# A change to a kernel

A Trainium2 kernel in Tile for eight cores. Each change is traced through the code before it is run; then its result is given, and at the end why.

## The inputs

From the reference program:

~~~python
kernel_name = 'mk_recurrent_d1_jaxref_r4_b4a310'
~~~

The reference program's inputs, by name, type and shape, before any split over the cores:

~~~text
L0_attn_x: bfloat16 [8, 512, 512]
L0_attn_Wq: bfloat16 [512, 512]
L0_attn_Wk: bfloat16 [512, 512]
L0_attn_Wv: bfloat16 [512, 512]
L0_attn_Wo: bfloat16 [512, 512]
L0_ffn_w_fc: bfloat16 [2048, 512]
L0_ffn_w_proj: bfloat16 [512, 2048]
~~~

## The kernel

This version passes the check below. Parts that the changes do not touch are left out, as marked.

~~~python
import math
import ml_dtypes
import numpy as np
from concourse import bass, mybir
from concourse.libnrt import PhysicalAddress, get_dma_mask_from_physical, logical_to_physical_core_id
BF = mybir.dt.bfloat16
F32 = mybir.dt.float32
ALU = mybir.AluOpType
ACTF = mybir.ActivationFunctionType
AX = mybir.AxisListType
CORES = ("core_a", "core_b", "hbm")
def input_shard_spec():
    return {
        "L0_attn_x": (CORES, None, None),
        "L0_attn_Wk": (("core_a", "core_b"), "hbm"),
        "L0_attn_Wv": (CORES, None),
        "L0_attn_Wo": (CORES, None),
        "L0_ffn_w_fc": (CORES, None),
        "L0_ffn_w_proj": (None, CORES),
    }
def _consts():
    p = np.arange(128)
    t = np.arange(512)
    j = (p % 32) // 2
    inv = np.exp(-math.log(10000.0) * (2.0 * j) / 32.0)
    ang = t[None, :] * inv[:, None]
    sign = np.where(p % 2 == 0, -1.0, 1.0)[:, None]
    table = np.concatenate([np.cos(ang), np.sin(ang) * sign], axis=1)
    return np.eye(128).astype(ml_dtypes.bfloat16), table.astype(ml_dtypes.bfloat16)
def kernel(tc, ins, outs):
    nc = tc.nc
    out = outs[0]
    S = 512
    ET = mybir.EngineType
# ... lines 35 to 41 left out
    with (
# ... lines 43 to 45 left out
        tc.tile_pool(name="rows", bufs=1, space=bass.MemoryType.DRAM) as rows,
# ... lines 47 to 49 left out
    ):
        ident = big.tile([128, 128], BF, name="ident")
        x_sb = big.tile([128, 4, S], BF, name="x_sb")
        wq_sb = big.tile([128, 4, 512], BF, name="wq_sb")
        wk_sb = big.tile([128, 256], BF, name="wk_sb")
        allK = big.tile([128, 8, 2, 128], BF, name="allK")
        vo_sb = big.tile([128, 512], BF, name="vo_sb")
        allVO = big.tile([128, 8, 4, 128], BF, name="allVO")
        fc_sb = big.tile([128, 2, 512], BF, name="fc_sb")
        pj_sb = big.tile([128, 4, 256], BF, name="pj_sb")
        cst = big.tile([128, 1024], BF, name="cst")
        cos = cst[:, 0:512]
        sin = cst[:, 512:1024]
        safe = big.tile([128, 8, 64], BF, name="safe")
        part_all = big.tile([128, 8, 2], F32, name="part_all")
        allF = big.tile([128, 8, 1024], BF, name="allF")
        allP = big.tile([128, 8, 1028], BF, name="allP")
        ev = [big.tile([128, 8, 512], BF, name="ev%d" % i) for i in range(2)]
        evn = [big.tile([128, 4, 512], BF, name="evn%d" % i) for i in range(2)]
        evh = [big.tile([128, 4, 256], BF, name="evh%d" % i) for i in range(4)]
# ... lines 70 to 83 left out
        zero = big.tile([128, 128], BF, name="zero")
        nc.gpsimd.memset(zero[:], 0.0)
        mhalf = big.tile([128, 4], F32, name="mhalf")
        nc.gpsimd.memset(mhalf[:], -0.5)
        ones_f = big.tile([128, 128], F32, name="ones_f")
        nc.gpsimd.memset(ones_f[:], 1.0)
        ones_b = big.tile([128, 128], BF, name="ones_b")
        nc.gpsimd.memset(ones_b[:], 1.0)
        v_sb = big.tile([128, 4, 16, 33], BF, name="v_sb")
# ... lines 93 to 102 left out
        ):
            sems = cc.sems
            def gather(k, dst, src):
                inc = cc.remote_dma_broadcast_einops(dst, src, remote_sem=sems[k], repeat="R p f -> S p R f")
                cc.wait_inc(sems[k], inc, acquire=[dst])
            stats = big.tile([128, 4, 6], F32, name="stats")
            mv = big.tile([128, 4, 2], F32, name="mv")
            ve2 = big.tile([128, 4], F32, name="ve2")
            rstd2 = big.tile([128, 4], F32, name="rstd2")
            ve1 = big.tile([128, 4], F32, name="ve1")
            rstd1 = big.tile([128, 4], F32, name="rstd1")
            cfac = big.tile([128, 4], F32, name="cfac")
            xf = big.tile([128, 4, S], BF, name="xf")
            xfT = big.tile([128, 4, S], BF, name="xfT")
            wTq = big.tile([128, 4, 512], BF, name="wTq")
            def ln_stats(tt):
                nc.vector.bn_stats(stats[:, tt, :], x_sb[:, tt, :])
            def ln_moments(tt):
                nc.vector.bn_aggr(mv[:, tt, :], stats[:, tt, :])
            def ln_scale(a, b):
                nc.vector.tensor_scalar(ve2[:, a:b], mv[:, a:b, 1], 1.0 + 1e-6, 1e-11, ALU.mult, ALU.add)
                nc.gpsimd.tensor_tensor(rstd2[:, a:b], ve2[:, a:b], mhalf[:, a:b], ALU.pow)
            def ln_apply(tt):
                nc.vector.tensor_scalar(xf[:, tt, :], x_sb[:, tt, :], mv[:, tt, 0:1], rstd2[:, tt : tt + 1], ALU.subtract, ALU.mult)
            def xf_transpose(tt, pt):
                for ic in range(4):
                    nc.tensor.transpose(pt[:, ic, :], xf[:, tt, ic * 128 : (ic + 1) * 128], ident[:])
            def w_transpose(src, half):
                pt = ps_mm.tile([128, 4, 256], BF, name="m%d" % half)
                for o in range(2):
                    for ic in range(4):
                        nc.tensor.transpose(pt[:, ic, o * 128 : (o + 1) * 128], src[:, half * 2 + o, ic * 128 : (ic + 1) * 128], ident[:])
                return pt
            def tok(tt):
                return slice(tt * 128, (tt + 1) * 128)
            def split(col, name):
                hi = big.tile([128, 4], BF, name=name + "_hi")
                lo = big.tile([128, 4], BF, name=name + "_lo")
                nc.vector.tensor_copy(hi[:], col[:])
                nc.vector.tensor_tensor(lo[:], col[:], hi[:], ALU.subtract)
                return hi, lo
            def row_broadcast(ps, parts):
                for k in range(4):
                    for j, part_k in enumerate(parts):
                        nc.tensor.matmul(ps[:, k * 128 : (k + 1) * 128], part_k[:, k : k + 1].to_broadcast([128, 128]), ident[:], start=j == 0, stop=j == 1)
            warm = ps_s.tile([128, 2, 512], F32, name="s")
# ... lines 149 to 168 left out
            def rope_cos(raw):
                qc = work.tile([128, 2, 512], BF, name="qc")
                for k in range(2):
                    nc.gpsimd.tensor_tensor(qc[:, k, :], raw[:, k, :], cosc[:], ALU.mult)
                return qc
            swap = [i ^ 1 for i in range(32)]
            def rope_sin(w, c0, raw, qc):
                sh = pp.tile([128, 2, 512], BF, name="pe")
                nc.vector.stream_shuffle(sh[:].rearrange("p a b -> p (a b)").bitcast(F32), raw[:].rearrange("p a b -> p (a b)").bitcast(F32), swap)
                qs = pp.tile([128, 2, 512], BF, name="pe")
                for k in range(2):
                    nc.vector.tensor_tensor(qs[:, k, :], sh[:, k, :], sinc[:], ALU.mult)
                nc.vector.tensor_tensor(qkT[:, w, c0 : c0 + 2, :], qc[:], qs[:], ALU.add)
            tot = big.tile([128, 2], F32, name="tot")
            gam = big.tile([128, 2], F32, name="gam")
            thr = big.tile([128, 2], F32, name="thr")
            nthr = big.tile([128, 2], F32, name="nthr")
            mineF = big.tile([128, 1024], BF, name="mineF")
            mineP = big.tile([128, 1028], BF, name="mineP")
            def thresholds():
                nc.vector.tensor_reduce(tot[:], part_all[:].rearrange("p r f -> p f r"), AX.X, ALU.add)
                nc.vector.tensor_scalar(nthr[:], tot[:], -0.5 / 1048576.0, -0.5e-6, ALU.mult, ALU.add)
                nc.vector.tensor_scalar(thr[:], tot[:], 0.5 / 1048576.0, 0.5e-6, ALU.mult, ALU.add)
                nc.vector.tensor_scalar(gam[:], tot[:], 1.0 / 1048576.0, None, ALU.mult)
            def ternary(t, k):
                neg = work.tile([128, 1024], BF, name="scr")
                pos = work.tile([128, 1024], BF, name="scr")
                nc.vector.tensor_scalar(neg[:], fpT[:, k, :], nthr[:, k : k + 1], None, ALU.is_lt)
                nc.vector.tensor_scalar(pos[:], fpT[:, k, :], thr[:, k : k + 1], None, ALU.is_gt)
                nc.vector.tensor_tensor(t, pos[:], neg[:], ALU.subtract)
            def values_of(tt):
                ps = ps_mm.tile([128, 512], F32, name="m%d" % (tt % 2))
                for ic in range(4):
                    nc.tensor.matmul(ps[:], xfT[:, ic, tok(tt)], allVO[:, :, ic, 0:64], start=ic == 0, stop=ic == 3)
                nc.scalar.activation(v_sb[:, tt, :, 0:32], ps[:].rearrange("p (h d) -> p h d", h=16), ACTF.Copy, scale=cfac[:, tt : tt + 1])
            def qk(w, c0, banks=None):
                ps = [b[:] for b in banks] if banks else ps_s.tile([128, 2, 512], F32, name="s")
# ... lines 206 to 211 left out
                raw = work.tile([128, 2, 512], BF, name="raw", bufs=3)
# ... lines 213 to 218 left out
            def run(gen):
                for raw in gen:
                    pass
                return raw
            qkT = big.tile([128, 2, 4, S], BF, name="qkT")
            part = big.tile([128, 2], F32, name="part")
            mineK = big.tile([128, 256], BF, name="mineK")
            mineVO = big.tile([128, 512], BF, name="mineVO")
            partm = big.tile([128, 2], F32, name="partm")
            fpT = big.tile([128, 2, 1024], BF, name="fpT")
            cosc = big.tile([128, 512], BF, name="cosc")
            sinc = big.tile([128, 512], BF, name="sinc")
            wqa = w_transpose(wq_sb, 0)
            nc.scalar.copy(wTq[:, :, 0:128], wqa[:, :, 0:128])
            kp = ps_av.tile([128, 2, 128], BF, name="av")
# ... lines 234 to 238 left out
            xp = [ps_av.tile([128, 4, 128], BF, name="av")]
            xf_transpose(0, xp[0])
            nc.scalar.copy(xfT[:, :, tok(0)], xp[0][:])
            xp.append(ps_av.tile([128, 4, 128], BF, name="av"))
            xf_transpose(1, xp[1])
            nc.scalar.copy(xfT[:, :, tok(1)], xp[1][:])
            xp.append(ps_s.tile([128, 4, 128], BF, name="s"))
            rawT = ps_s.tile([128, 2, 1024], BF, name="s")
# ... lines 247 to 251 left out
            xp.append(ps_av.tile([128, 4, 128], BF, name="av"))
# ... lines 253 to 259 left out
            vop = ps_av.tile([128, 4, 128], BF, name="av")
# ... lines 261 to 265 left out
            scr = work.tile([128, 1024], BF, name="scr")
# ... lines 267 to 271 left out
            cb = ps_av.tile([128, 512], F32, name="av")
            row_broadcast(cb, cparts)
            gp = ps_av.tile([128, 512], F32, name="av")
# ... lines 275 to 280 left out
            raw_q1 = run(qk(0, 2, [ps_mm.tile([128, 512], F32, name="m%d" % k) for k in range(2)]))
# ... lines 282 to 299 left out
            hT = big.tile([128, 16, S], BF, name="hT")
            sums = {}
            def up(r):
                ps = ps_s.tile([128, 2, 512], F32, name="s")
# ... lines 304 to 317 left out
            def hidden_sum(r):
                h1 = work.tile([128, S], BF, name="h1", bufs=3)
                nc.gpsimd.tensor_tensor(h1[:], hT[:, 2 * r, :], hT[:, 2 * r + 1, :], ALU.add)
                sums[r][0] = h1
            def hidden_square(r):
                sq = work.tile([128, 2, S], BF, name="sq")
                h = hT[:, 2 * r : 2 * r + 2, :]
                nc.vector.tensor_tensor(sq[:], h, h, ALU.mult)
                sums[r][1] = sq
            def hidden_square_sum(r):
                sq = sums[r][1]
                h2 = work.tile([128, S], BF, name="h2", bufs=3)
                nc.vector.tensor_tensor(h2[:], sq[:, 0, :], sq[:, 1, :], ALU.add)
                sums[r][1] = h2
            def hidden_stats(r, ks):
                for k in ks:
                    for tt in range(4):
                        nc.tensor.matmul(st_ps[:, k, tt : tt + 1], sums[r][k][:, tok(tt)], ones_b[:, 0:1], start=False, stop=r == 7, skip_group_check=True)
            for r in range(8):
                up(r)
                if r == 2:
                    rc = ps_mm.tile([128, 4], F32, name="m0")
                    for oc in range(4):
                        for fo in range(2):
                            o = fo * 512 + oc * 128
                            nc.tensor.matmul(rc[:, oc : oc + 1], mineP[:, o : o + 128], ones_b[:, 0:1], start=fo == 0, stop=fo == 1)
                    nc.vector.tensor_copy(mineP[:, 1024:1028], rc[:])
                    gather(2, allP[:], mineP[:])
                    st_ps = ps_av.tile([128, 2, 4], F32, name="av")
                    nc.tensor.matmul(st_ps[:].rearrange("p a b -> p (a b)"), zero[:], zero[:, 0:8], start=True, stop=False, skip_group_check=True)
                if r == 7:
                    hidden_stats(5, (0, 1))
                if r == 5:
                    rcs = big.tile([128, 4], F32, name="rcs")
                    nc.vector.tensor_reduce(rcs[:], allP[:, :, 1024:1028].rearrange("p r f -> p f r"), AX.X, ALU.add)
                    line = rows.tile([4, 128], F32, name="rcs_line")
                    rs = big.tile([128, 512], F32, name="rs")
                    nc.sync.dma_start(out=line[:, :].rearrange("k p -> p k"), in_=rcs[:])
                    nc.sync.dma_start(out=rs[:], in_=line[:, :].rearrange("k p -> (k p)").partition_broadcast(128))
            inv_sqrt = 1.0 / math.sqrt(32.0)
            order = [0, 2, 3, 1]
            groups = {0: [4], 1: [2, 2], 2: [1, 1, 1, 1], 3: [1, 1, 1, 1]}
            units = [(qt, sum(groups[qt][:k]), nh) for qt in order for k, nh in enumerate(groups[qt])]
            rec_all = big.tile([128, 64], F32, name="rec_all")
            first = [sum(nh * 4 for _, _, nh in units[:u]) for u in range(len(units))]
            recs = [rec_all[:, k : k + nh * 4].rearrange("p (a b c) -> p a b c", b=4, c=1) for k, (_, _, nh) in zip(first, units)]
            pes = {}
            gates = {}
            ctxs = {}
            ctxTs = {}
            pos = {}
            nm = big.tile([128, 4], F32, name="nm")
            hs = big.tile([128, 4], F32, name="hs")
            ps_of = {}
            down_ps = {}
            def scores(u):
                qt, c0, nh = units[u]
                n = qt + 1
                ps = [ps_s.tile([128, 2, 512], F32, name="s") for _ in range(2)]
                for ci in range(nh):
                    for kc in range(n):
                        for j in range(4):
                            o = (ci * n + kc) * 128
                            nc.tensor.matmul(
                                ps[j // 2][:, j % 2, o : o + 128],
                                qkT[j * 32 : j * 32 + 32, 1, c0 + ci, tok(kc)],
                                qkT[j * 32 : j * 32 + 32, 0, c0 + ci, tok(qt)],
                                start=True,
                                stop=True,
                            )
                ps_of[u] = ps
            def exps(u, half):
                qt, c0, nh = units[u]
                n = qt + 1
                pe = pp.tile([128, 2, nh, n, 128], BF, name="pe")
                nc.scalar.activation(
                    pe[:].rearrange("p b c k q -> p b (c k q)"), ps_of[u][half][:, :, 0 : nh * n * 128], ACTF.Exp, scale=inv_sqrt
                )
                pes[u, half] = pe
            def causal(u, half):
                qt, c0, nh = units[u]
                pe = pes[u, half]
                nc.gpsimd.affine_select(
                    pe[:, :, :, qt, :], pe[:, :, :, qt, :],
                    pattern=[[0, 2], [0, nh], [1, 128]], compare_op=ALU.is_ge, fill=0.0, base=0, channel_multiplier=-1,
                )
            def values(u, part, half):
# ... lines 405 to 407 left out
                if half == 0:
                    ctxs[u, part] = ps_av.tile([128, nc2, 4, 33], F32, name="av")
                av = ctxs[u, part]
                pe = pes[u, half]
                for j in (2 * half, 2 * half + 1):
                    for ci in range(nc2):
                        h = (c0 + part * 2 + ci) * 4 + j
                        for kc in range(n):
                            nc.tensor.matmul(av[:, ci, j, :], pe[:, j % 2, part * 2 + ci, kc, :], v_sb[:, kc, h, :], start=kc == 0, stop=kc == n - 1)
            def normalise(u, part):
                nc2 = min(units[u][2], 2)
                av = ctxs[u, part]
                ctx = work.tile([128, nc2, 4, 32], BF, name="ctx", bufs=4)
                rec = recs[u][:, part * 2 : part * 2 + nc2]
                nc.vector.reciprocal(rec, av[:, :, :, 32:33])
                nc.vector.tensor_tensor(ctx[:], av[:, :, :, 0:32], rec.to_broadcast([128, nc2, 4, 32]), ALU.mult)
                ctxs[u, part] = ctx
            def flip(u, part):
                nc2 = min(units[u][2], 2)
                ctx = ctxs.pop((u, part))
                ct = ps_av.tile([128, nc2, 128], BF, name="av")
                for ci in range(nc2):
                    nc.tensor.transpose(ct[:, ci, :], ctx[:, ci].rearrange("p a b -> p (a b)"), ident[:])
                ctxTs[u, part] = ct
            def keep(u, part, engine="V"):
                ct = ctxTs[u, part]
                ctxT = work.tile([128, min(units[u][2], 2), 128], BF, name="ctxT", bufs=4)
                if engine == "A":
                    nc.scalar.copy(ctxT[:], ct[:])
                else:
                    nc.vector.tensor_copy(ctxT[:], ct[:])
                ctxTs[u, part] = ctxT
            def wo(u, part, ci):
                qt, c0, nh = units[u]
                ctxT = ctxTs[u, part]
                c = c0 + part * 2 + ci
                if c == 0:
                    pos[qt] = ps_mm.tile([128, 512], F32, name="m1")
                po = pos[qt]
                nc.tensor.matmul(po[:], ctxT[:, ci, :], allVO[:, :, c, 64:128], start=c == 0, stop=c == 3, skip_group_check=True)
            po_half = {}
            down_half = {}
            def half_bank(table, h, bank):
                if h not in table:
                    table[h] = ps_s.tile([128, 2, 512], F32, name="s")[:, 0, 0:256] if h else ps_mm.tile([128, 512], F32, name=bank)[:, 0:256]
                return table[h]
            def wo_last(u, part, ci, h):
                c = units[u][1] + part * 2 + ci
                po = half_bank(po_half, h, "m1")
                nc.tensor.matmul(po, ctxTs[u, part][:, ci, :], allVO[:, h * 4 : h * 4 + 4, c, 64:128], start=c == 0, stop=c == 3)
            def down_last(i, h):
                c = i - 48
                o = (c % 2) * 512 + h * 256
                ps = half_bank(down_half, h, "m0")
                nc.tensor.matmul(ps, hT[:, c, tok(order[3])], allP[:, c // 2, o : o + 256], start=c == 0, stop=c == 15)
            def down(i):
                k, c = divmod(i, 16)
                qt = order[k]
                if c == 0:
                    down_ps[k] = ps_mm.tile([128, 512], F32, name="m0")
                nc.tensor.matmul(down_ps[k][:], hT[:, c, tok(qt)], allP[:, c // 2, (c % 2) * 512 : (c % 2) * 512 + 512], start=c == 0, stop=c == 15)
            us, ths, hus = {}, {}, {}
            whole = slice(0, 512)
            def column_half(k):
                return slice(k * 256, k * 256 + 256)
            def once(table, k, dtype, name, bufs=2):
                if k not in table:
                    table[k] = work.tile([128, 512], dtype, name=name, bufs=bufs)
                return table[k]
            def drain(k, cols=whole):
                u = once(us, k, F32, "u")
                qt = order[k]
                ps = down_half[cols.start // 256] if k == 3 else down_ps[k][:, cols]
                nc.vector.scalar_tensor_tensor(u[:, cols], rs[:, cols], nm[:, qt : qt + 1], ps, ALU.mult, ALU.add)
            def squash(k, cols=whole):
                th = once(ths, k, F32, "th")
                nc.scalar.activation(th[:, cols], us[k][:, cols], ACTF.Tanh, scale=hs[:, order[k] : order[k] + 1])
            def halve(k, engine="V", cols=whole):
                hu = once(hus, k, BF, "hu")
                if engine == "A":
                    nc.scalar.activation(hu[:, cols], us[k][:, cols], ACTF.Copy, scale=hs[:, order[k] : order[k] + 1])
                    return
                nc.vector.tensor_scalar(hu[:, cols], us[k][:, cols], hs[:, order[k] : order[k] + 1], None, ALU.mult)
            def gate(k, cols=whole):
                g = once(gates, order[k], BF, "g", 4)
                nc.vector.scalar_tensor_tensor(g[:, cols], ths[k][:, cols], 1.0, hus[k][:, cols], ALU.add, ALU.mult)
            sgs = {}
            def gated(k):
                qt = order[k]
                sgs[k] = work.tile([128, 512], BF, name="sg")
                nc.vector.tensor_tensor(sgs[k][:], pos[qt][:], gates[qt][:], ALU.mult)
            def residual(k, engine="V"):
                qt = order[k]
                sg = sgs[k]
                y = evn[0][:, 0, :] if k == 2 else work.tile([128, 512], BF, name="y")[:]
                (nc.gpsimd if engine == "P" else nc.vector).tensor_tensor(y, sg[:], x_sb[:, qt, :], ALU.add)
                sgs[k] = y
            def publish(k):
                qt = order[k]
                if k == 2:
                    send([[(evn[0], sems[5]), (evn[1], sems[6])]])
                    for h in range(2):
                        nc.sync.dma_start(out=out[4 * h : 4 * h + 4, tok(qt), :].rearrange("r p d -> p r d"), in_=evn[h][:])
                    return
                gather(3 + k, ev[k][:], sgs[k])
                nc.sync.dma_start(out=out[:, tok(qt), :].rearrange("r p d -> p r d"), in_=ev[k][:])
            yh = {}
            sgh = {}
            def finish_gate(k):
                cols = column_half(k)
                sgh[k] = work.tile([128, 256], BF, name="sgh")
                nc.vector.tensor_tensor(sgh[k][:], po_half[k], gates[order[3]][:, cols], ALU.mult)
            def finish_half(k):
                nc.vector.tensor_tensor(evh[2 * k][:, 0, :], sgh[k][:], x_sb[:, order[3], column_half(k)], ALU.add)
            def send(pieces, between=None):
                for arm in tc.SwitchCoreId([ET.Pool], n=512):
                    node, base = arm.pa.node_id, arm.logical - arm.logical % 8
                    cores = [logical_to_physical_core_id(base + r, node, trn_type="TRN2") for r in range(8)]
                    masks = [get_dma_mask_from_physical(c, cores[0]) for c in cores]
                    to, me = PhysicalAddress.from_phys(cores[0]), arm.logical % 8
                    for k, targets in enumerate(pieces):
                        dst, sem = targets[me // 4]
                        if me:
                            src = targets[0][0][:, 0, :]
                            cc.remote_dma(dst[:, me % 4, :], src, remote_sem=sem, pid=to.pnc, routing_id=to.rid, dma_engine_mask=masks[me])
                        if k == 0 and between:
                            between()
                    if me == 0:
                        for targets in pieces:
                            for (dst, sem), senders in zip(targets, (masks[1:4], masks[4:8])):
                                cc.wait_inc(sem, sum(bin(m).count("1") for m in senders), acquire=[dst[:]])
            good = big.tile([128, 1], mybir.dt.int32, name="good")
            same = big.tile([128, 64], BF, name="same")
            def check_sums():
                inside = big.tile([128, 64], BF, name="inside")
                nc.gpsimd.tensor_scalar(inside[:], rec_all[:], 1e-25, None, ALU.is_ge)
                nc.gpsimd.tensor_scalar(same[:], rec_all[:], 1e25, None, ALU.is_le)
                nc.gpsimd.tensor_tensor(same[:], inside[:], same[:], ALU.mult)
            def share_check():
                inc = cc.remote_dma_broadcast_einops(safe[:], same[:], remote_sem=sems[13], repeat="R p f -> S p R f")
                cc.wait_inc(sems[13], inc, acquire=[safe[:]])
            def total_good():
                cp = ps_s.tile([128, 2, 512], F32, name="s")
                nc.tensor.matmul(cp[:, 0, :], ones_b[:], safe[:].rearrange("p r f -> p (r f)"), start=True, stop=True)
                total = big.tile([128, 1], F32, name="total")
                junk = work.tile([128, 512], BF, name="y")
                nc.scalar.activation(junk[:], cp[:, 0, :], ACTF.Copy, accum_out=total[:])
                nc.scalar.copy(good[:], total[:])
            def send_last():
                send([[(evh[2 * k + h], sems[9 + 2 * k + h]) for h in range(2)] for k in range(2)], share_check)
                for k in range(2):
                    for h in range(2):
                        nc.sync.dma_start(out=out[4 * h : 4 * h + 4, tok(order[3]), k * 256 : k * 256 + 256].rearrange("r p d -> p r d"), in_=evh[2 * k + h][:])
            def norm_mean():
                nc.vector.tensor_scalar(nm[:], st_ps[:, 0, :], -1.0 / 2048.0, None, ALU.mult)
            hv = big.tile([128, 4], F32, name="hv")
            def norm_scale():
                hq = big.tile([128, 4], F32, name="hq")
                nc.vector.tensor_scalar(hv[:], st_ps[:, 1, :], 1.0 / 2048.0, None, ALU.mult)
                nc.vector.tensor_tensor(hq[:], nm[:], nm[:], ALU.mult)
                nc.vector.tensor_tensor(hv[:], hv[:], hq[:], ALU.subtract)
                nc.vector.tensor_scalar(hv[:], hv[:], 0.0, 1e-6, ALU.max, ALU.add)
            def norm_pow():
                nc.gpsimd.tensor_tensor(hs[:], hv[:], mhalf[:], ALU.pow)
            def norm_gain():
                nc.vector.tensor_scalar(hs[:], hs[:], gam[:, 1:2], 0.5, ALU.mult, ALU.mult)
            plan = """
            D0 HC GEL D1 D2 ST6 D3 TBL D4 SQ HA S0 D5 HB D6 EA0 D7 ST7b ST7a D8 NS D9 EB0 D10 MA0 D11 D12 D13 S1 MB0 VA0.0 VA0.1 EA1
            D14 D15 HSP EB1 U0 VB0.0 VB0.1 X0.0 S2 MB1 D16 MA1 X0.1 EB2 F0.0 D17 C0.0 D18 HS EA2 VA1.0 MB2 W0.0.0 H0 W0.0.1 T0 VB1.0
            MA2 S3 X1.0 F0.1 D19 EA3 G0 D20 D21 C0.1 EB3 VA2.0 MA3 VB2.0 D22 X2.0 W0.1.0 MB3 S4 F1.0 F2.0 W0.1.1 EB4 C1.0 C2.0 D23
            SG0 D24 EA4 D25 MB4 VA3.0 Y0 VB3.0 W1.0.0 X3.0 MA4 S5 P0 W2.0.0 EA5 VA4.0 VB4.0 D26 X4.0 D27 EB5 D28 MA5 F3.0 F4.0 D29
            D30 C3.0@A D31 C4.0@A MB5 S6 U1 W3.0.0 EA6 W4.0.0 VA5.0 H1 D32 D33 EB6 D34 MA6 VB5.0 D35 X5.0 T1 D36 MB6 S7 D37 G1 EA7
            D38 D39 D40 SG1 D41 EB7 MA7 D42 Y1 D43 D44 P1 VA6.0 S8 MB7 VB6.0 EA8 F5.0 D45 X6.0 D46 D47 C5.0 VA7.0 EB8 U2 MA8 VB7.0
            F6.0 W5.0.0 C6.0 H2 T2 D48a MB8 S9 X7.0 W6.0.0 EA9 G2 D49a VA8.0 VB8.0 F7.0 D50a X8.0 D51a EB9 D52a MA9 D53a C7.0 D54a
            D55a F8.0 W7.0.0 C8.0@A D56a MB9 S10 W8.0.0 EA10 D57a VA9.0 SG2 D58a D59a D60a D61a EB10 D62a Y2 MA10 D63a VB9.0 U3a
            D48b D49b P2 D50b X9.0 D51b MB10 T3a D52b VA10.0 D53b H3a D54b F9.0 G3a VB10.0 C9.0@A D55b D56b X10.0 D57b D58b W9.0.0a
            W9.0.0b W9.0.1b KA W9.0.1a F10.0 D59b D60b C10.0@A D61b D62b D63b W10.0.0b W10.0.0a U3b W10.0.1a W10.0.1b SG3a H3b@A
            Y3a T3b G3b SG3b Y3b
            """.split()
            def do(token):
                token, _, engine = token.partition("@")
                extra = [engine] if engine else []
                if token in fixed:
                    fixed[token](*extra)
                    return
                if token[0] in "DW" and token[-1] in "ab":
                    args = [int(a) for a in token[1:-1].split(".")]
                    (down_last if token[0] == "D" else wo_last)(*args, "ab".index(token[-1]))
                    return
                name = token.rstrip("0123456789.")
                args = [int(a) for a in token[len(name) :].split(".")]
                steps[name](*args, *extra)
            fixed = {
                "GEL": lambda: None,
                "HC": lambda: None,
                "U3a": lambda: drain(3, column_half(0)),
                "U3b": lambda: drain(3, column_half(1)),
                "T3a": lambda: squash(3, column_half(0)),
                "T3b": lambda: squash(3, column_half(1)),
                "H3a": lambda e="V": halve(3, e, column_half(0)),
                "H3b": lambda e="V": halve(3, e, column_half(1)),
                "G3a": lambda: gate(3, column_half(0)),
                "G3b": lambda: gate(3, column_half(1)),
                "SG3a": lambda: finish_gate(0),
                "SG3b": lambda: finish_gate(1),
                "Y3a": lambda: finish_half(0),
                "Y3b": lambda: finish_half(1),
                "TBL": lambda: nc.scalar.preload_act_table_set("exp_and_others"),
                "HA": lambda: hidden_sum(7),
                "SQ": lambda: hidden_square(7),
                "HB": lambda: hidden_square_sum(7),
                "ST6": lambda: hidden_stats(6, (0, 1)),
                "ST7a": lambda: hidden_stats(7, (0,)),
                "ST7b": lambda: hidden_stats(7, (1,)),
                "NS": lambda: (norm_mean(), norm_scale()),
                "HSP": norm_pow,
                "HS": norm_gain,
                "KA": check_sums,
                "KP": share_check,
            }
            steps = {
                "S": scores,
                "EA": lambda u: exps(u, 0),
                "EB": lambda u: exps(u, 1),
                "MA": lambda u: causal(u, 0),
                "MB": lambda u: causal(u, 1),
                "VA": lambda u, p: values(u, p, 0),
                "VB": lambda u, p: values(u, p, 1),
                "X": normalise,
                "F": flip,
# ... lines 638 to 643 left out
                "G": gate,
                "SG": gated,
                "Y": residual,
                "P": publish,
# ... lines 648 to 652 left out
            n_good = nc.values_load(good[0:1, 0:1], min_val=0, max_val=65536, skip_runtime_bounds_check_because="a count of 65536 comparisons")
        with tc.If(n_good < 65536):
            ys = [hT[:, qt, :] for qt in range(4)]
            def slow_tile(qt):
                n = qt + 1
                po = ps_mm.tile([128, 512], F32, name="m1")
                for c in range(4):
                    ctx = work.tile([128, 1, 4, 32], BF, name="ctx", bufs=4)
                    for j in range(4):
                        rows = slice(j * 32, j * 32 + 32)
                        ps = ps_s.tile([128, 2, 512], F32, name="s")
                        nc.tensor.matmul(ps[:, 0, 0 : n * 128], qkT[rows, 0, c, tok(qt)], qkT[rows, 1, c, 0 : n * 128], start=True, stop=True)
                        sc = work.tile([128, 512], F32, name="u")
                        nc.scalar.copy(sc[:, 0 : n * 128], ps[:, 0, 0 : n * 128])
                        nc.gpsimd.affine_select(
                            sc[:, tok(qt)], sc[:, tok(qt)],
                            pattern=[[-1, 128]], compare_op=ALU.is_ge, fill=-3e38, base=0, channel_multiplier=1,
                        )
                        top = work.tile([128, 2], F32, name="top")
                        nc.vector.tensor_reduce(top[:, 0:1], sc[:, 0 : n * 128], AX.X, ALU.max)
                        nc.vector.tensor_scalar(top[:, 1:2], top[:, 0:1], -inv_sqrt, None, ALU.mult)
                        pe = pp.tile([128, 4, 128], BF, name="pe")
                        nc.scalar.activation(
                            pe[:, 0:n, :].rearrange("p a b -> p (a b)"), sc[:, 0 : n * 128], ACTF.Exp, scale=inv_sqrt, bias=top[:, 1:2]
                        )
                        tp = ps_av.tile([128, 4, 128], BF, name="av")
                        for kc in range(n):
                            nc.tensor.transpose(tp[:, kc, :], pe[:, kc, :], ident[:])
                        pT = pp.tile([128, 4, 128], BF, name="pe")
                        nc.vector.tensor_copy(pT[:, 0:n, :], tp[:, 0:n, :])
                        av = ps_av.tile([128, 33], F32, name="av")
                        for kc in range(n):
                            nc.tensor.matmul(av[:], pT[:, kc, :], v_sb[:, kc, c * 4 + j, :], start=kc == 0, stop=kc == n - 1)
                        inv = work.tile([128, 1], F32, name="inv")
                        nc.vector.reciprocal(inv[:], av[:, 32:33])
                        nc.vector.tensor_scalar(ctx[:, 0, j, :], av[:, 0:32], inv[:, 0:1], None, ALU.mult)
                    ct = ps_av.tile([128, 128], BF, name="av")
                    nc.tensor.transpose(ct[:], ctx[:, 0].rearrange("p a b -> p (a b)"), ident[:])
                    ctxT = work.tile([128, 1, 128], BF, name="ctxT", bufs=4)
                    nc.vector.tensor_copy(ctxT[:, 0, :], ct[:])
                    nc.tensor.matmul(po[:], ctxT[:, 0, :], allVO[:, :, c, 64:128], start=c == 0, stop=c == 3)
                sg = work.tile([128, 512], BF, name="sg")
                nc.vector.tensor_tensor(sg[:], po[:], gates[qt][:], ALU.mult)
                nc.vector.tensor_tensor(ys[qt], sg[:], x_sb[:, qt, :], ALU.add)
            for qt in range(4):
                slow_tile(qt)
            all_ys = [e[:] for e in ev] + [allF[:, :, k * 512 : k * 512 + 512] for k in range(2)]
            with tc.collective(replica_groups=[list(range(8))], shared_outs=all_ys, sems=4) as cc:
                for qt in range(4):
                    inc = cc.remote_dma_broadcast_einops(all_ys[qt], ys[qt], remote_sem=cc.sems[qt], repeat="R p f -> S p R f")
                    cc.wait_inc(cc.sems[qt], inc, acquire=[all_ys[qt]])
                    nc.sync.dma_start(out=out[:, tok(qt), :].rearrange("r p d -> p r d"), in_=all_ys[qt])
~~~

## The check

Each version is built for the chip and then run in the instruction-level simulator with its race detector on. The run must end, and the outputs must be finite and agree with the reference within bounds. A version can fail by a data race, a semaphore race, a deadlock, NaN or inf, wrong values, a read of memory that it has not written, or a refusal by the build. The simulator fills memory that was never written with NaN and refuses most reads of bytes that still belong to an earlier tile. Tile gives a tile its slot at its first write; tiles of one tag take their slots in the order in which the code first writes them, while other ready work may be reordered; a deadlock over slots is found when the kernel is built. The race detector takes semaphore waits and drains, with what follows from them, as order. Queue order serves between TensorE's matmuls and transposes, except in the row-tile case below; on another engine it does not order a compute instruction's write after an earlier compute instruction's read, whatever the distance. It also counts as data races, when nothing orders them, two engines on one PSUM bank and 32-partition quadrant, reads included; two matmuls from different row tiles of one tiling mode into one bank and quadrant; and two Pool instructions in which different Q7 cores both read or both write the same 16 partitions, the cores being counted from each operand's start partition. A wait on an engine's compute instruction covers its earlier compute instructions. Most reads of SBUF or PSUM bytes last written under another tensor's name are refused, padding included.

## Change 1, to the kernel above

~~~diff
--- before.py
+++ after.py
@@ -470,7 +470,7 @@
             whole = slice(0, 512)
             def column_half(k):
                 return slice(k * 256, k * 256 + 256)
-            def once(table, k, dtype, name, bufs=2):
+            def once(table, k, dtype, name, bufs=4):
                 if k not in table:
                     table[k] = work.tile([128, 512], dtype, name=name, bufs=bufs)
                 return table[k]
@@ -483,19 +483,33 @@
                 th = once(ths, k, F32, "th")
                 nc.scalar.activation(th[:, cols], us[k][:, cols], ACTF.Tanh, scale=hs[:, order[k] : order[k] + 1])
             def halve(k, engine="V", cols=whole):
-                hu = once(hus, k, BF, "hu")
+                hu = once(hus, k, BF, "hu", 2)
                 if engine == "A":
                     nc.scalar.activation(hu[:, cols], us[k][:, cols], ACTF.Copy, scale=hs[:, order[k] : order[k] + 1])
                     return
                 nc.vector.tensor_scalar(hu[:, cols], us[k][:, cols], hs[:, order[k] : order[k] + 1], None, ALU.mult)
             def gate(k, cols=whole):
+                part = k + cols.start // 256
+                if part in late:
+                    sgs[part] = work.tile([128, cols.stop - cols.start], BF, name="sg%d" % (k == 3))
+                    nc.vector.scalar_tensor_tensor(sgs[part][:], ths[k][:, cols], 1.0, pus[part][:], ALU.add, ALU.mult)
+                    return
                 g = once(gates, order[k], BF, "g", 4)
                 nc.vector.scalar_tensor_tensor(g[:, cols], ths[k][:, cols], 1.0, hus[k][:, cols], ALU.add, ALU.mult)
-            sgs = {}
-            def gated(k):
+            late = {0, 1, 2}
+            sgs, pus = {}, {}
+            def gated(k, cols=whole):
                 qt = order[k]
-                sgs[k] = work.tile([128, 512], BF, name="sg")
-                nc.vector.tensor_tensor(sgs[k][:], pos[qt][:], gates[qt][:], ALU.mult)
+                part = k + cols.start // 256
+                po = po_half[part - 3] if k == 3 else pos[qt][:]
+                name = "%s%d" % ("pu" if part in late else "sg", k == 3)
+                t = work.tile([128, cols.stop - cols.start], BF, name=name)
+                if part in late:
+                    pus[part] = t
+                    nc.vector.scalar_tensor_tensor(t[:], po, hs[:, qt : qt + 1], us[k][:, cols], ALU.mult, ALU.mult)
+                else:
+                    sgs[part] = t
+                    nc.vector.tensor_tensor(t[:], po, gates[qt][:, cols], ALU.mult)
             def residual(k, engine="V"):
                 qt = order[k]
                 sg = sgs[k]
@@ -512,13 +526,8 @@
                 gather(3 + k, ev[k][:], sgs[k])
                 nc.sync.dma_start(out=out[:, tok(qt), :].rearrange("r p d -> p r d"), in_=ev[k][:])
             yh = {}
-            sgh = {}
-            def finish_gate(k):
-                cols = column_half(k)
-                sgh[k] = work.tile([128, 256], BF, name="sgh")
-                nc.vector.tensor_tensor(sgh[k][:], po_half[k], gates[order[3]][:, cols], ALU.mult)
             def finish_half(k):
-                nc.vector.tensor_tensor(evh[2 * k][:, 0, :], sgh[k][:], x_sb[:, order[3], column_half(k)], ALU.add)
+                nc.vector.tensor_tensor(evh[2 * k][:, 0, :], sgs[3 + k][:], x_sb[:, order[3], column_half(k)], ALU.add)
             def send(pieces, between=None):
                 for arm in tc.SwitchCoreId([ET.Pool], n=512):
                     node, base = arm.pa.node_id, arm.logical - arm.logical % 8
@@ -572,17 +581,17 @@
             def norm_gain():
                 nc.vector.tensor_scalar(hs[:], hs[:], gam[:, 1:2], 0.5, ALU.mult, ALU.mult)
             plan = """
-            D0 HC GEL D1 D2 ST6 D3 TBL D4 SQ HA S0 D5 HB D6 EA0 D7 ST7b ST7a D8 NS D9 EB0 D10 MA0 D11 D12 D13 S1 MB0 VA0.0 VA0.1 EA1
-            D14 D15 HSP EB1 U0 VB0.0 VB0.1 X0.0 S2 MB1 D16 MA1 X0.1 EB2 F0.0 D17 C0.0 D18 HS EA2 VA1.0 MB2 W0.0.0 H0 W0.0.1 T0 VB1.0
-            MA2 S3 X1.0 F0.1 D19 EA3 G0 D20 D21 C0.1 EB3 VA2.0 MA3 VB2.0 D22 X2.0 W0.1.0 MB3 S4 F1.0 F2.0 W0.1.1 EB4 C1.0 C2.0 D23
-            SG0 D24 EA4 D25 MB4 VA3.0 Y0 VB3.0 W1.0.0 X3.0 MA4 S5 P0 W2.0.0 EA5 VA4.0 VB4.0 D26 X4.0 D27 EB5 D28 MA5 F3.0 F4.0 D29
-            D30 C3.0@A D31 C4.0@A MB5 S6 U1 W3.0.0 EA6 W4.0.0 VA5.0 H1 D32 D33 EB6 D34 MA6 VB5.0 D35 X5.0 T1 D36 MB6 S7 D37 G1 EA7
-            D38 D39 D40 SG1 D41 EB7 MA7 D42 Y1 D43 D44 P1 VA6.0 S8 MB7 VB6.0 EA8 F5.0 D45 X6.0 D46 D47 C5.0 VA7.0 EB8 U2 MA8 VB7.0
-            F6.0 W5.0.0 C6.0 H2 T2 D48a MB8 S9 X7.0 W6.0.0 EA9 G2 D49a VA8.0 VB8.0 F7.0 D50a X8.0 D51a EB9 D52a MA9 D53a C7.0 D54a
-            D55a F8.0 W7.0.0 C8.0@A D56a MB9 S10 W8.0.0 EA10 D57a VA9.0 SG2 D58a D59a D60a D61a EB10 D62a Y2 MA10 D63a VB9.0 U3a
-            D48b D49b P2 D50b X9.0 D51b MB10 T3a D52b VA10.0 D53b H3a D54b F9.0 G3a VB10.0 C9.0@A D55b D56b X10.0 D57b D58b W9.0.0a
-            W9.0.0b W9.0.1b KA W9.0.1a F10.0 D59b D60b C10.0@A D61b D62b D63b W10.0.0b W10.0.0a U3b W10.0.1a W10.0.1b SG3a H3b@A
-            Y3a T3b G3b SG3b Y3b
+            D0 HC GEL D1 D2 D3 D4 TBL ST6 HA SQ S0 D5 HB D6 EB0 D7 ST7b ST7a D8 NS D9 EA0 D10 MB0 D11 D12 D13 S1 MA0 D14 EA1 D15 U0
+            HSP EB1 VA0.0 VA0.1 VB0.0 VB0.1 X0.0 D16 MA1 S2 HS MB1 D17 X0.1 EB2 F0.0 D18 C0.0 D19 EA2 F0.1 D20 MB2 VA1.0 VB1.0
+            C0.1@A D21 MA2 X1.0 T0 S3 D22 EA3 VA2.0 F1.0 VB2.0 W0.0.0 X2.0 EB3 W0.0.1 MA3 W0.1.0 W0.1.1 C1.0@A F2.0 MB3 S4 SG0
+            C2.0@A VA3.0 D23 EA4 D24 G0 D25 EB4 D26 MA4 VB3.0 D27 Y0@P X3.0 D28 S5 VA4.0 F3.0 MB4 EA5 W1.0.0 C3.0 W2.0.0 P0 VB4.0
+            D29 EB5 X4.0 W3.0.0 MA5 D30 D31 F4.0 VA5.0 U1 MB5 C4.0@A S6 W4.0.0 EA6 VB5.0 SG1 D32 D33 D34 EB6 X5.0 D35 MA6 D36 D37 T1
+            D38 MB6 S7 D39 G1 EA7 D40 D41 D42 Y1@P D43 EB7 VA6.0 VB6.0 F5.0 D44 P1 X6.0 D45 MB7 S8 C5.0 MA7 F6.0 D46 EA8 C6.0 D47
+            VA7.0 U2 VB7.0 W5.0.0 EB8 MA8 W6.0.0 X7.0 D48a D49a VA8.0 T2 F7.0 MB8 S9 C7.0@A D50a D51a EB9 VB8.0 W7.0.0 X8.0 D52a
+            D53a D54a EA9 D55a MB9 F8.0 D56a D57a C8.0 D58a D59a W8.0.0 MA9 S10 SG2 D60a D61a EA10 D62a VA9.0 G2 VB9.0 D63a EB10
+            X9.0 MA10 D48b D49b D50b Y2 D51b D52b F9.0 U3a VA10.0 MB10 C9.0@A D53b D54b H3a@A D55b D56b P2 W9.0.0a T3a VB10.0
+            W9.0.0b D57b X10.0 D58b D59b D60b D61b G3a D62b KA F10.0 D63b W9.0.1a C10.0 W9.0.1b U3b W10.0.0b W10.0.0a W10.0.1a H3b@A
+            W10.0.1b SG3a T3b Y3a G3b SG3b Y3b
             """.split()
             def do(token):
                 token, _, engine = token.partition("@")
@@ -608,8 +617,8 @@
                 "H3b": lambda e="V": halve(3, e, column_half(1)),
                 "G3a": lambda: gate(3, column_half(0)),
                 "G3b": lambda: gate(3, column_half(1)),
-                "SG3a": lambda: finish_gate(0),
-                "SG3b": lambda: finish_gate(1),
+                "SG3a": lambda: gated(3, column_half(0)),
+                "SG3b": lambda: gated(3, column_half(1)),
                 "Y3a": lambda: finish_half(0),
                 "Y3b": lambda: finish_half(1),
                 "TBL": lambda: nc.scalar.preload_act_table_set("exp_and_others"),
@@ -623,7 +632,6 @@
                 "HSP": norm_pow,
                 "HS": norm_gain,
                 "KA": check_sums,
-                "KP": share_check,
             }
             steps = {
                 "S": scores,
@@ -653,49 +661,61 @@
             n_good = nc.values_load(good[0:1, 0:1], min_val=0, max_val=65536, skip_runtime_bounds_check_because="a count of 65536 comparisons")
         with tc.If(n_good < 65536):
             ys = [hT[:, qt, :] for qt in range(4)]
-            def slow_tile(qt):
-                n = qt + 1
+            acc = big.tile([128, 4, 512], F32, name="acc")
+            mask = big.tile([128, 4, 512], BF, name="mask")
+            nc.vector.memset(acc[:], 0.0)
+            nc.gpsimd.memset(mask[:], 0.0)
+            for qt in range(4):
+                nc.gpsimd.affine_select(
+                    mask[:, qt, :], mask[:, qt, :],
+                    pattern=[[-1, 512]], compare_op=ALU.is_ge, fill=-3e38, base=128 * qt, channel_multiplier=1,
+                )
+            def slow_heads(c, qt):
+                q = work.tile([128, 128], BF, name="q")
+                k = work.tile([128, 512], BF, name="k")
+                qs, ks = (qkT[:, w, :, :].rearrange("p c s -> p (c s)") for w in range(2))
+                nc.scalar.copy(q[:], qs[:, bass.ds(c * 512 + qt * 128, 128)])
+                nc.scalar.copy(k[:], ks[:, bass.ds(c * 512, 512)])
+                ctx = work.tile([128, 1, 4, 32], BF, name="ctx", bufs=4)
+                for j in range(4):
+                    rows = slice(j * 32, j * 32 + 32)
+                    ps = ps_s.tile([128, 2, 512], F32, name="s")
+                    nc.tensor.matmul(ps[:, 0, :], q[rows, :], k[rows, :], start=True, stop=True)
+                    sc = work.tile([128, 512], F32, name="sc")
+                    nc.vector.tensor_tensor(sc[:], ps[:, 0, :], mask[:, bass.ds(qt, 1), :].rearrange("p a b -> p (a b)"), ALU.add)
+                    top = work.tile([128, 2], F32, name="top")
+                    nc.vector.tensor_reduce(top[:, 0:1], sc[:], AX.X, ALU.max)
+                    nc.vector.tensor_scalar(top[:, 1:2], top[:, 0:1], -inv_sqrt, None, ALU.mult)
+                    pe = pp.tile([128, 4, 128], BF, name="pe")
+                    nc.scalar.activation(pe[:].rearrange("p a b -> p (a b)"), sc[:], ACTF.Exp, scale=inv_sqrt, bias=top[:, 1:2])
+                    tp = ps_av.tile([128, 4, 128], BF, name="av")
+                    for kc in range(4):
+                        nc.tensor.transpose(tp[:, kc, :], pe[:, kc, :], ident[:])
+                    pT = pp.tile([128, 4, 128], BF, name="pe")
+                    nc.vector.tensor_copy(pT[:], tp[:])
+                    av = ps_av.tile([128, 33], F32, name="av")
+                    for kc in range(4):
+                        nc.tensor.matmul(av[:], pT[:, kc, :], v_sb[:, kc, bass.ds(c * 4 + j, 1), :].rearrange("p a b -> p (a b)"), start=kc == 0, stop=kc == 3)
+                    inv = work.tile([128, 1], F32, name="inv")
+                    nc.vector.reciprocal(inv[:], av[:, 32:33])
+                    nc.vector.tensor_scalar(ctx[:, 0, j, :], av[:, 0:32], inv[:, 0:1], None, ALU.mult)
+                ct = ps_av.tile([128, 128], BF, name="av")
+                nc.tensor.transpose(ct[:], ctx[:, 0].rearrange("p a b -> p (a b)"), ident[:])
+                ctxT = work.tile([128, 1, 128], BF, name="ctxT", bufs=4)
+                nc.vector.tensor_copy(ctxT[:, 0, :], ct[:])
                 po = ps_mm.tile([128, 512], F32, name="m1")
-                for c in range(4):
-                    ctx = work.tile([128, 1, 4, 32], BF, name="ctx", bufs=4)
-                    for j in range(4):
-                        rows = slice(j * 32, j * 32 + 32)
-                        ps = ps_s.tile([128, 2, 512], F32, name="s")
-                        nc.tensor.matmul(ps[:, 0, 0 : n * 128], qkT[rows, 0, c, tok(qt)], qkT[rows, 1, c, 0 : n * 128], start=True, stop=True)
-                        sc = work.tile([128, 512], F32, name="u")
-                        nc.scalar.copy(sc[:, 0 : n * 128], ps[:, 0, 0 : n * 128])
-                        nc.gpsimd.affine_select(
-                            sc[:, tok(qt)], sc[:, tok(qt)],
-                            pattern=[[-1, 128]], compare_op=ALU.is_ge, fill=-3e38, base=0, channel_multiplier=1,
-                        )
-                        top = work.tile([128, 2], F32, name="top")
-                        nc.vector.tensor_reduce(top[:, 0:1], sc[:, 0 : n * 128], AX.X, ALU.max)
-                        nc.vector.tensor_scalar(top[:, 1:2], top[:, 0:1], -inv_sqrt, None, ALU.mult)
-                        pe = pp.tile([128, 4, 128], BF, name="pe")
-                        nc.scalar.activation(
-                            pe[:, 0:n, :].rearrange("p a b -> p (a b)"), sc[:, 0 : n * 128], ACTF.Exp, scale=inv_sqrt, bias=top[:, 1:2]
-                        )
-                        tp = ps_av.tile([128, 4, 128], BF, name="av")
-                        for kc in range(n):
-                            nc.tensor.transpose(tp[:, kc, :], pe[:, kc, :], ident[:])
-                        pT = pp.tile([128, 4, 128], BF, name="pe")
-                        nc.vector.tensor_copy(pT[:, 0:n, :], tp[:, 0:n, :])
-                        av = ps_av.tile([128, 33], F32, name="av")
-                        for kc in range(n):
-                            nc.tensor.matmul(av[:], pT[:, kc, :], v_sb[:, kc, c * 4 + j, :], start=kc == 0, stop=kc == n - 1)
-                        inv = work.tile([128, 1], F32, name="inv")
-                        nc.vector.reciprocal(inv[:], av[:, 32:33])
-                        nc.vector.tensor_scalar(ctx[:, 0, j, :], av[:, 0:32], inv[:, 0:1], None, ALU.mult)
-                    ct = ps_av.tile([128, 128], BF, name="av")
-                    nc.tensor.transpose(ct[:], ctx[:, 0].rearrange("p a b -> p (a b)"), ident[:])
-                    ctxT = work.tile([128, 1, 128], BF, name="ctxT", bufs=4)
-                    nc.vector.tensor_copy(ctxT[:, 0, :], ct[:])
-                    nc.tensor.matmul(po[:], ctxT[:, 0, :], allVO[:, :, c, 64:128], start=c == 0, stop=c == 3)
-                sg = work.tile([128, 512], BF, name="sg")
-                nc.vector.tensor_tensor(sg[:], po[:], gates[qt][:], ALU.mult)
+                nc.tensor.matmul(po[:], ctxT[:, 0, :], allVO[:, :, bass.ds(c, 1), 64:128].rearrange("p r a b -> p r (a b)"), start=True, stop=True)
+                a = acc[:, bass.ds(qt, 1), :].rearrange("p a b -> p (a b)")
+                nc.vector.tensor_tensor(a, a, po[:], ALU.add)
+            with tc.For_i(0, 4, 1) as c:
+                with tc.For_i(0, 4, 1) as qt:
+                    slow_heads(c, qt)
+            for k, qt in enumerate(order):
+                sc = work.tile([128, 512], F32, name="sc")
+                nc.vector.scalar_tensor_tensor(sc[:], acc[:, qt, :], hs[:, qt : qt + 1], us[k][:], ALU.mult, ALU.mult)
+                sg = work.tile([128, 512], BF, name="sg0")
+                nc.vector.scalar_tensor_tensor(sg[:], ths[k][:], 1.0, sc[:], ALU.add, ALU.mult)
                 nc.vector.tensor_tensor(ys[qt], sg[:], x_sb[:, qt, :], ALU.add)
-            for qt in range(4):
-                slow_tile(qt)
             all_ys = [e[:] for e in ev] + [allF[:, :, k * 512 : k * 512 + 512] for k in range(2)]
             with tc.collective(replica_groups=[list(range(8))], shared_outs=all_ys, sems=4) as cc:
                 for qt in range(4):
~~~

### Trace

1. The hunks in order.
 - `once` default goes from `bufs=2` to `bufs=4`: tags `u` and `th`, F32 [128, 512].
 - `halve` passes 2 for `hu`. `gate` gets a `late` branch, writing `sg0` from `ths` and `pus`. `gated` takes columns and writes `pu0` (parts 0 to 2) or `sg1` (parts 3 and 4).
 - `finish_gate` and tag `sgh` go; `finish_half` reads `sgs[3 + k]`.
 - `plan` is reordered: H0 to H2 gone, SGk before Gk for k = 0..2, Y0 and Y1 on Pool.
 - `SG3a`, `SG3b` are remapped; `KP` is removed.
 - The fallback branch gets big tiles `acc` and `mask`, work tags `q`, `k`, `sc`, and nested `For_i` loops with `bass.ds` offsets.

2. Part numbers. `part = k + cols.start // 256`: k = 0, 1, 2 with `whole` give 0, 1, 2, all in `late`. k = 3 gives 3 for the first half and 4 for the second, neither in `late`. So `gate(3, ...)` still fills `gates[order[3]]` from `hus[3]`, and `gated(3, ...)` reads `po_half[0]` or `po_half[1]`, storing `sgs[3]`, `sgs[4]`, the keys that `finish_half` reads. The indices agree.

3. Algebra of the late form. Before: (th + 1) * (u * hs) * po, rounded at g. After: `pus` = po * hs * u, then (th + 1) * pus. The factors are the same; only the bf16 rounding point moves. `nc.vector.scalar_tensor_tensor(t[:], po, hs[...], us[k][:, cols], ...)` has one PSUM tensor, po, and one SBUF tensor. The Trainium skill's PSUM page allows VectorE at most one PSUM tensor input, so the operand pair is legal.

4. Do producers precede consumers in the new plan? For k = 0: U0, HS, T0, W0.1.1, SG0, G0, Y0, P0. For k = 1: U1, W4.0.0, SG1, T1, G1, Y1, P1. For k = 2: U2, T2, W8.0.0, SG2, G2, Y2, P2. For k = 3: U3a, H3a, T3a, G3a, then SG3a after W10.0.1a, then Y3a; the b half runs U3b, H3b, T3b, G3b, SG3b, Y3b. Every dictionary key exists when it is read.

5. Could the new order make a PSUM slot cycle? Tag `m0`: D16 follows U0, D32 follows U1, D48a follows U2. Tag `m1`: W1.0.0 follows SG0, W5.0.0 follows SG1, W9.0.0a follows SG2. Tag `s`: S1 follows EB0 and EA0; S6 follows EA5 and EB5; S10 follows EB9 and EA9; D48b follows EA10 and EB10. Each new tile comes after the readers that free the old one.

6. Tag `av`, at the tight case of two slots: VA0.0 and VA0.1 take both; F0.0 follows X0.0 and F0.1 follows X0.1; VA1.0 follows C0.0; VA2.0 follows C0.1. In the middle, VA4.0 follows C2.0, F3.0 follows X3.0, and F4.0 follows C3.0. At the end F9.0 follows X9.0 and VA10.0 follows C8.0. Each release comes earlier in program order, so no cycle appears.

7. Pool residuals. `residual(0, "P")` reads `sg0` and `x_sb`, both SBUF bf16, and writes `y` in SBUF. No PSUM operand reaches GpSimd. Tile tracks the cross-engine edges.

8. Does the added SBUF fit? The printed `big` tiles are added first, per partition in bytes, small ones padded to 32.
 - From `ident` to `evh`: 256 + 4096 + 4096 + 512 + 4096 + 1024 + 8192 + 2048 × 3 + 1024 + 64 + 16384 + 16448 + 16384 + 8192 + 8192 = 95104.
 - `zero`, `mhalf`, `ones_f`, `ones_b`, `v_sb`: 256 + 32 + 512 + 256 + 4224 = 5280, reaching 100384.
 - Statistics columns 288; `xf`, `xfT`, `wTq` 12288; threshold columns 128; `mineF`, `mineP` 4128; `qkT` 8192; the `part` pair, `mineK`, `mineVO` 1600; `fpT` 4096; `cosc`, `sinc` 2048: reaching 133152.
 - `hT` 16384, `rcs` and `rs` 2080, `rec_all` and the remaining small tiles about 700: reaching about 152320.

9. The `work` pool before the change. Explicit counts: `raw` 6144, `h1` 3072, `h2` 3072, `ctx` 2048, `ctxT` 2048, `u` 4096, `th` 4096, `hu` 2048, `g` 4096, total 30720. Default-count tags per slot: `qc`, `scr`, `sq` 6144, `sg` 1024, `y` 1024, `sgh` 512, `top` and `inv` 64, total 8768. The pool's default count is on a left-out line, but `ternary` holds `neg` and `pos` of tag `scr` live together into one subtract, so at least two slots exist: 17536. `pe` in `pp` holds `sh` and `qs` together, at least 4096. The old floor is 152320 + 30720 + 17536 + 4096 = 204672 bytes, about 199.9 KiB. The skill's SBUF page gives about 208 KiB usable per partition, 212992 bytes, so the old kernel fits with at most about 8 KiB spare, less what left-out lines hold.

10. The growth. `u` and `th` each gain two slots of 2048: 8192. `pu0` adds 2 × 1024 = 2048; `sg0` and `sg1` replace `sg` and `sgh` at equal size. `q` 2 × 256, `k` 2 × 1024 and `sc` 2 × 2048 add 6656. `acc` is 4 × 512 × 4 = 8192 and `mask` 4 × 512 × 2 = 4096. The sum is 29184 bytes.

11. New floor: 204672 + 29184 = 233856 bytes. That exceeds the about 208 KiB by about 21000, and even the whole active 224 KiB, 229376, by 4480, with nothing counted for the left-out lines. Could anything offset it? The diff removes no `big` tile; `gates` keeps its 4 slots of `g` although one use remains, and `hu` keeps 2. Could the fallback's tiles overlay dead ones? `acc` and `mask` are new names in the same open pool `big`, and `q`, `k`, `sc` are new tags in the same open pool `work`. Without `offset=`, slots are shared only within a tag, so the printed lines show no overlay.

12. The remaining fallback code. `acc` is zeroed before the loops; `mask` is zeroed and then selected per qt. All 16 (c, qt) trips add to `acc`. `us` and `ths` stay live through four slots, and `hs` in its own `big` tile. Masked columns give exp of about -3e38, which is 0, so the full 512-key form has the same meaning. No earlier data fault shows.

13. Weighing. The main path's ordering, keys and PSUM slots close. The space sum does not: the added tiles exceed the partition on a floor made only of printed tiles. This would be met at build, before any run, on every schedule. Reuse of dead space by the allocator is the remaining way to pass. The forecast is a refusal by the build for lack of SBUF space.

Verdict before the run: the build refuses it (chance of passing: 25 in 100).

### Result

The version was refused by the build.

~~~text
ValueError: Not enough space for pool "work" with 63.625 kb per partition, max_allocated=0 in MemoryType.SB. There was 47.03125 kb per partition left
Pool allocated at kernel.py:55
~~~

## Trying a fix

Step 11 found this fault. Pool `work` asks for 63.625 kb where 47.03125 kb were left, so 16.59375 kb are missing. Step 10's new tiles cause it: `acc` and `mask` take 12 of the space left, and the new slots enlarge `work`. The repair reuses dead storage.

~~~diff
--- before.py
+++ after.py
@@ -492,8 +492,8 @@
                 part = k + cols.start // 256
                 if part in late:
-                    sgs[part] = work.tile([128, cols.stop - cols.start], BF, name="sg%d" % (k == 3))
+                    sgs[part] = work.tile([128, cols.stop - cols.start], BF, name="h2", bufs=3)
                     nc.vector.scalar_tensor_tensor(sgs[part][:], ths[k][:, cols], 1.0, pus[part][:], ALU.add, ALU.mult)
                     return
-                g = once(gates, order[k], BF, "g", 4)
+                g = once(gates, order[k], BF, "hu", 2)
                 nc.vector.scalar_tensor_tensor(g[:, cols], ths[k][:, cols], 1.0, hus[k][:, cols], ALU.add, ALU.mult)
             late = {0, 1, 2}
@@ -503,6 +503,6 @@
                 part = k + cols.start // 256
                 po = po_half[part - 3] if k == 3 else pos[qt][:]
-                name = "%s%d" % ("pu" if part in late else "sg", k == 3)
-                t = work.tile([128, cols.stop - cols.start], BF, name=name)
+                name, bufs = ("hu", 2) if part in late else ("h2", 3)
+                t = work.tile([128, cols.stop - cols.start], BF, name=name, bufs=bufs)
                 if part in late:
                     pus[part] = t
@@ -514,5 +514,5 @@
                 qt = order[k]
                 sg = sgs[k]
-                y = evn[0][:, 0, :] if k == 2 else work.tile([128, 512], BF, name="y")[:]
+                y = evn[0][:, 0, :] if k == 2 else work.tile([128, 512], BF, name="h1", bufs=3)[:]
                 (nc.gpsimd if engine == "P" else nc.vector).tensor_tensor(y, sg[:], x_sb[:, qt, :], ALU.add)
                 sgs[k] = y
@@ -560,5 +560,5 @@
                 nc.tensor.matmul(cp[:, 0, :], ones_b[:], safe[:].rearrange("p r f -> p (r f)"), start=True, stop=True)
                 total = big.tile([128, 1], F32, name="total")
-                junk = work.tile([128, 512], BF, name="y")
+                junk = work.tile([128, 512], BF, name="h1", bufs=3)
                 nc.scalar.activation(junk[:], cp[:, 0, :], ACTF.Copy, accum_out=total[:])
                 nc.scalar.copy(good[:], total[:])
@@ -661,9 +661,9 @@
             n_good = nc.values_load(good[0:1, 0:1], min_val=0, max_val=65536, skip_runtime_bounds_check_because="a count of 65536 comparisons")
         with tc.If(n_good < 65536):
-            ys = [hT[:, qt, :] for qt in range(4)]
-            acc = big.tile([128, 4, 512], F32, name="acc")
-            mask = big.tile([128, 4, 512], BF, name="mask")
-            nc.vector.memset(acc[:], 0.0)
-            nc.gpsimd.memset(mask[:], 0.0)
+            ys = [hT[:, 8 + qt, :] for qt in range(4)]
+            acc = hT[:].rearrange("p a b -> p (a b)").bitcast(F32)[:, 0:2048]
+            mask = hT[:, 12:16, :]
+            nc.vector.memset(acc, 0.0)
+            nc.gpsimd.memset(mask, 0.0)
             for qt in range(4):
                 nc.gpsimd.affine_select(
@@ -672,6 +672,6 @@
                 )
             def slow_heads(c, qt):
-                q = work.tile([128, 128], BF, name="q")
-                k = work.tile([128, 512], BF, name="k")
+                q = work.tile([128, 128], BF, name="h2", bufs=3)
+                k = work.tile([128, 512], BF, name="h1", bufs=3)
                 qs, ks = (qkT[:, w, :, :].rearrange("p c s -> p (c s)") for w in range(2))
                 nc.scalar.copy(q[:], qs[:, bass.ds(c * 512 + qt * 128, 128)])
@@ -682,5 +682,5 @@
                     ps = ps_s.tile([128, 2, 512], F32, name="s")
                     nc.tensor.matmul(ps[:, 0, :], q[rows, :], k[rows, :], start=True, stop=True)
-                    sc = work.tile([128, 512], F32, name="sc")
+                    sc = work.tile([128, 512], F32, name="scr")
                     nc.vector.tensor_tensor(sc[:], ps[:, 0, :], mask[:, bass.ds(qt, 1), :].rearrange("p a b -> p (a b)"), ALU.add)
                     top = work.tile([128, 2], F32, name="top")
@@ -706,5 +706,5 @@
                 po = ps_mm.tile([128, 512], F32, name="m1")
                 nc.tensor.matmul(po[:], ctxT[:, 0, :], allVO[:, :, bass.ds(c, 1), 64:128].rearrange("p r a b -> p r (a b)"), start=True, stop=True)
-                a = acc[:, bass.ds(qt, 1), :].rearrange("p a b -> p (a b)")
+                a = acc[:, bass.ds(qt * 512, 512)]
                 nc.vector.tensor_tensor(a, a, po[:], ALU.add)
             with tc.For_i(0, 4, 1) as c:
@@ -712,7 +712,7 @@
                     slow_heads(c, qt)
             for k, qt in enumerate(order):
-                sc = work.tile([128, 512], F32, name="sc")
-                nc.vector.scalar_tensor_tensor(sc[:], acc[:, qt, :], hs[:, qt : qt + 1], us[k][:], ALU.mult, ALU.mult)
-                sg = work.tile([128, 512], BF, name="sg0")
+                sc = work.tile([128, 512], F32, name="scr")
+                nc.vector.scalar_tensor_tensor(sc[:], acc[:, qt * 512 : qt * 512 + 512], hs[:, qt : qt + 1], us[k][:], ALU.mult, ALU.mult)
+                sg = work.tile([128, 512], BF, name="h2", bufs=3)
                 nc.vector.scalar_tensor_tensor(sg[:], ths[k][:], 1.0, sc[:], ALU.add, ALU.mult)
                 nc.vector.tensor_tensor(ys[qt], sg[:], x_sb[:, qt, :], ALU.add)
~~~

The views into `hT` return 12288 bytes to the space left, giving 59.03125 kb. Sharing the dead tags `h1`, `h2`, `hu` and `scr` cuts `work` from 65152 to 47232 bytes, below its size before the change, so a later pool should fit too. Slot orders in `plan` close. The risks are dynamic offsets on the float32 view of `hT` and faults in the reordered plan or the loops that the refusal hid. Chance of passing: 70 in 100.

The patched version passed the check.

The run confirms that the build finds room and that the reordered `plan` passes; the patched version was not run on a chip. The patch cures the fault for the check, with `bufs=4` for `u` and `th` kept. It gives up separate slots: `pus`, `hu` and `g` now share two. The try called `hu` a dead tag, which is wrong: `halve` still writes it for k = 3, so in the main path it is shared between tiles in use and its order in `plan` matters. The byte totals in the forecast assume two default slots, a left-out value. No hunk was tested alone.

## Why change 1 failed

Without `offset=`, tiles share slots only within a tag, and each tag holds its largest tile times its `bufs` for as long as its pool is open, inside `tc.If` too. The pools share the roughly 208 KiB per partition that the Trainium skill's SBUF page gives as usable. Before the change `work` took 48256 bytes by the same count, and the fallback branch borrowed tag `u` for its scores and needed no `acc` or `mask`.

On a chip. The build refuses this version, so no program exists and nothing reaches a chip.

The trace in hindsight. The forecast was right. Steps 9 to 11 decided it: recounted, 29184 bytes of growth, of which 16896 lie in `work` and 12288 in `big`, and a floor of 233856.

Step 9 rested on a left-out default slot count and inferred at least two from `ternary`; the size in the message matches exactly two. The doubt of steps 11 and 13, whether the allocator might overlay dead space, is settled: it did not, and the patched version had to name the shared storage itself.

Steps 5 and 6 assumed slot counts that are not printed. The patched version keeps the new `plan` and PSUM tags and passes, so no slot cycle or data fault showed there. The pass does not say whether the fallback branch was executed.

Step 3 is wrong that only the rounding point moves. Before the change both `hu` and `g` were bfloat16 on the way to `sg`; after it only `pus` is, so one rounding is also gone. This has no part in the refusal.

To carry over. When a change adds tile names or raises `bufs` in pools that stay open together, add up every tag times its slots in bytes, fallback-branch tiles included, because a tile traced inside `tc.If` still takes its pool's space.
